# A change to a kernel

A Trainium2 kernel in raw Bass. Each change is traced through the code before it is run; then its result is given, and at the end why.

## The inputs

From the reference program:

~~~python
kernel_name = 'mk_flamingo_gated_d2_seqx_r4_7173f2'
~~~

The reference program's inputs, by name, type and shape:

~~~text
x: float32 [16, 128, 256]
ctx_1024: float32 [16, 128, 256]
mask_Bx1xS2_bk0: bool [16, 1, 128]
g_xattn: float32 [2]
g_ffn: float32 [2]
L0_ffn_Wg: float32 [256, 8]
L0_ffn_W_in: float32 [8, 256, 1024]
L0_ffn_W_out: float32 [8, 512, 256]
L1_xattn_Wq: float32 [256, 256]
L1_xattn_bq: float32 [256]
L1_xattn_Wk: float32 [256, 256]
L1_xattn_bk: float32 [256]
L1_xattn_Wv: float32 [256, 256]
L1_xattn_bv: float32 [256]
L1_ffn_gate_w: float32 [8, 256]
L1_ffn_w1: float32 [8, 256, 1024]
L1_ffn_w2: float32 [8, 1024, 256]
~~~

## The kernel

This version passes the check below. Parts that the changes do not touch are left out, as marked.

~~~python
import math
from contextlib import ExitStack
import numpy as np
import concourse.bass as bass
from concourse import mybir
ALU = mybir.AluOpType
ACT = mybir.ActivationFunctionType
AX = mybir.AxisListType
F32 = mybir.dt.float32
F32R = mybir.dt.float32r
BF16 = mybir.dt.bfloat16
I32 = mybir.dt.int32
U32 = mybir.dt.uint32
U8 = mybir.dt.uint8
P = 128
NB, S, D = 16, 128, 256
T = NB * S
DC = D // P
E, K = 8, 2
QB = 4
NQ = NB // QB
QN = QB * P
NG = K * NB
F0 = 512
F1 = 1024
CAP = math.ceil(K * T / E * 1.25)
CT = CAP // P
TILES0 = E * CT
PAIRS = (CT + 1) // 2
FULL1 = K * T // P
TILES1 = FULL1 + E - 1
NA = max(TILES0, TILES1 + 1)
HALF = CAP // 2
FB0 = F0 // P
FB1 = F1 // P
PIECES = 4
STEPS0 = 2 * FB0
LN_EPS = 1e-5
NEG = -1.0e30
WIN = DC * 2 * F0
WOUT0 = F0 // P * D
WOUT1 = F1 // P * D
SCALE = 1.0 / math.sqrt(D)
# ... lines 44 to 49 left out
CF_W = _at
CB = {"before": (0, P), "ones": (P, 2 * P)}
def constants():
    f = np.zeros((P, CF_W), np.float32)
    r = np.arange(P)
    def put(name, value):
        f[:, slice(*CF[name])] = value
# ... lines 57 to 60 left out
    put("reset", np.tile(np.arange(NG) > 0, E)[None, :])
# ... lines 62 to 71 left out
def build(nc, x, ctxt, mask, g_xattn, g_ffn, wg0, w_in, w_out, wq, bq, wk, bk, wvT, bv, wg1T, w1, w2, cf_d, out):
    with ExitStack() as ctx:
        def sb(name, shape, dt=F32):
            return ctx.enter_context(nc.sbuf_tensor(name, shape, dt))
        def sem(name):
            return ctx.enter_context(nc.semaphore(name))
        xn_rows = [nc.dram_tensor(f"xn_rows{layer}", [T, D], F32) for layer in (0, 1)]
        y_rows = [nc.dram_tensor(f"y_rows{layer}", [K * T + NA * P, D], F32) for layer in (0, 1)]
# ... lines 80 to 109 left out
        lg = sb("lg", [P, NB, E])
        pr = sb("pr", [P, NB, E])
# ... lines 112 to 135 left out
        def context_at(name, q):
            at = {"cT": (raw[:, WIN + WOUT0:WIN + WOUT0 + DC * QN], flat(ys[:, QB:2 * QB, :]))[q % 2],
                  "cT again": (raw[:, WIN + WOUT0:WIN + WOUT0 + DC * QN], flat(xT[:, :, :]),
                               flat(xn[:, 1]), flat(xT[:, :, :]))[q]}[name]
            return at.rearrange("p (c n) -> p c n", c=DC)
# ... lines 141 to 146 left out
        def psum(name):
            return ctx.enter_context(nc.psum_tensor(name, [P, 2, 512], F32))
        PA, PB, PC, PD = psum("PA"), psum("PB"), psum("PC"), psum("PD")
        def c(name):
            return cf[:, CF[name][0]:CF[name][1]]
        ident, decay = c("ident"), c("decay")
        before, ones_b = (cb[:, a:b] for a, b in (CB["before"], CB["ones"]))
        def tiles_of(pair):
            return range(2 * pair, min(2 * pair + 2, CT))
        def bank0(pair):
            return PB[:, pair % 2, 0:len(tiles_of(pair)) * D].rearrange("p (t c n) -> p t c n", c=DC, n=P)
        def pair_at(x, pair):
            at = tiles_of(pair)
            return x[:, :, at[0] * P:(at[-1] + 1) * P].rearrange("p c (t n) -> p t c n", n=P)
        def hid_at(h, s):
            half, fb = divmod(s, FB0)
            return h[:, fb * CAP + half * HALF:fb * CAP + (half + 1) * HALF]
        def place(n, q):
            return n + (q if n == 3 else 0)
        def xn3(q):
            return 0 if q == NQ - 2 else 1
        def yk(layer, q, k):
            if layer == 0:
                return ((ys[:, 0:QB, :], ys[:, QB:2 * QB, :]),
                        (xg[:, 2 * CT - QB:2 * CT, :], ring[:, 0:QB * D].rearrange("p (b d) -> p b d", b=QB)))[q % 2][k]
            rows = cx[:, :, :] if q < 2 else gT[:, :, :].rearrange("p c (b d) -> p (c b) d", d=D)
            return rows[:, (2 * (q % 2) + k) * QB:(2 * (q % 2) + k + 1) * QB, :]
        cf_in, cb_ready, g_in, small_in, mask_in = (sem(n) for n in ("cf_in", "cb_ready", "g_in", "small_in", "mask_in"))
        x_in = [sem(f"x_in{q}") for q in range(NQ)]
        ctx_in = [sem(f"ctx_in{q}") for q in range(NQ)]
        zero_ready, zero_out = sem("zero_ready"), sem("zero_out")
        sq_ready, ret_done, ret_used = sem("sq_ready"), sem("ret_done"), sem("ret_used")
        evac_ready, evac_done = sem("evac_ready"), sem("evac_done")
        v_ready = sem("v_ready")
        var_ready, sd_ready = sem("var_ready"), sem("sd_ready")
        coef_ready, xn0_ready, wide_ready, pad_ready = (sem(n) for n in (
            "coef_ready", "xn0_ready", "wide_ready", "pad_ready"))
        xn_ready, lg_done, tanh_ready = sem("xn_ready"), sem("lg_done"), sem("tanh_ready")
        xn_out0 = [sem("xn_out0a"), sem("xn_out0b")]
        xn_out1 = [sem("xn_out1a"), sem("xn_out1b")]
        chain = sem("dve_chain")
        e_arg, e_ready = sem("e_arg"), sem("e_ready")
        oh_ready, rank_done, map_ready, map_done = (sem(n) for n in ("oh_ready", "rank_done", "map_ready", "map_done"))
        oha_ready, part_ready, group_ready = sem("oha_ready"), sem("part_ready"), sem("group_ready")
        rows_ready = sem("rows_ready")
        win_in, wout_in = [[sem(f"{n}{layer}") for layer in (0, 1)] for n in ("win_in", "wout_in")]
        win_hi, win_lo, wout_hi, wout_lo = [[sem(f"{n}{layer}") for layer in (0, 1)] for n in (
            "win_hi", "win_lo", "wout_hi", "wout_lo")]
        g0_in = [sem(f"g0_in{s}") for s in range(2 * CT)]
        s0_out = [sem(f"s0_out{s}") for s in range(2 * CT)]
# ... lines 197 to 221 left out
        def early(t):
            return [t - 3] if 3 <= t < NQ else []
        def late(t):
            return {NQ: [NQ - 3, NQ - 2], NQ + 1: [NQ - 1]}.get(t, [])
# ... lines 226 to 230 left out
        VAR, COEF, XN = {}, {}, {}
# ... lines 232 to 236 left out
        for t in range(NQ + 2):
            first, last = ([(3, q) for q in quads] for quads in (early(t), late(t)))
            for order, norms in ((VAR, ((2, t), (3, t - 2))), (COEF, first + [(2, t)] + last),
                                 (XN, [(2, t)] + first + last)):
                for n, q in norms:
                    if 0 <= q < NQ:
                        order[n, q] = len(order) + 1
        def tiles(dram, row0, n):
            return dram[row0:row0 + n * P, :].rearrange("(b p) d -> p b d", p=P)
        TAB_EXPERT, TAB_SPLIT, TAB_LANDED, TAB_NUMBER = range(4)
# ... lines 247 to 250 left out
        def scores_at(q):
            return (PA[:, 0, :], PD[:, 1, :])[q % 2]
        def piece_in(n):
            at = (n % 2) * F1 + (n // 2) * 512
            return slice(at, at + 512)
        def piece_out(n):
            return slice(WIN + n * WOUT1 // PIECES, WIN + (n + 1) * WOUT1 // PIECES)
        def number(engine):
            return engine.value_load(tabi[0:1, TAB_NUMBER, 0:1], min_val=FULL1, max_val=TILES1)
        block = ctx.enter_context(nc.Block())
        @block.sync
        def _(sp):
# ... lines 263 to 280 left out
            def load(layer, wanted, first):
                src, n = ((w_in_v, w_out_v), (w1_v, w2_v))[layer][1 - first], (DC, (FB0, FB1)[layer])[1 - first]
                dst = raw[:, 0:WIN] if first else raw[:, WIN:WIN + (WOUT0, WOUT1)[layer]]
                sp.dma_start(dst.rearrange("p (c f) -> p c f", c=n), src[wanted])\
                    .then_inc((win_in if first else wout_in)[layer], 16)
            load(0, 0, False)
            sp.wait_ge(zero_ready, 1)
            for n in range(K * NQ):
                sp.dma_start(tiles(y_rows[0], n * QN, QB), ys[:, 0:QB, :]).then_inc(zero_out, 16)
            for q in range(NQ):
                sp.wait_ge(xn_ready, XN[1, q])
                sp.dma_start(tiles(xn_rows[0], q * QN, QB), xn[:, q % 2]).then_inc(xn_out0[q % 2], 16)
            sp.wait_ge(ret_done, NQ)
            load(0, 0, True)
# ... lines 295 to 300 left out
            def fetch(layer, q):
                for k in range(K):
                    sp.dma_start(yk(layer, q, k), tiles(y_rows[layer], k * T + q * QN, QB)).then_inc(y_in[q], 16)
            for hi, lo, first in ((win_hi[0], win_lo[0], True), (wout_hi[0], wout_lo[0], False)):
                sp.wait_ge(hi, (DC if first else 1) * E)
# ... lines 306 to 313 left out
            for q in range(NQ):
                sp.wait_ge(xn_ready, XN[3, q])
                sp.dma_start(tiles(xn_rows[1], q * QN, QB), xn[:, xn3(q)]).then_inc(xn_out1[xn3(q)], 16)
            sp.wait_ge(tab_ready, 1)
            with sp.Fori(0, TILES1) as j:
# ... lines 319 to 352 left out
            def gather0(e):
                for t in range(CT):
                    s = (e % 2) * CT + t
                    pool.indirect_dma_start(xg[:, s, :], None, xn_rows[0].ap(), bass.IndirectOffsetOnAxis(
                        ap=row_x[:, e * CT + t:e * CT + t + 1], axis=0)).then_inc(g0_in[s], 16)
            def scatter0(e):
                for t in range(CT):
                    s = (e % 2) * CT + t
                    pool.wait_ge(y0_evac, 2 + e * CT + t + 1)
                    pool.indirect_dma_start(y_rows[0].ap(), bass.IndirectOffsetOnAxis(
                        ap=row_y[:, e * CT + t:e * CT + t + 1], axis=0), ys[:, s, :], None).then_inc(s0_out[s], 16)
                    if e >= 1:
                        pool.wait_ge(s0_out[s - CT if s >= CT else s + CT], 16 * ((e + 1) // 2))
                        pool.sem_inc(ys0_free, 1)
            def group_part(layer):
                pool.wait_ge(oha_ready, layer + 1)
                pool.tensor_tensor(rhs_a[:, :, NA:2 * NA], oha[:, :, :],
                                   c("group1").unsqueeze(2).broadcast_to([P, NG, NA]), ALU.mult)\
                    .then_inc(group_ready, 1)
            def value_bias(q):
                pool.wait_ge(evac_done, EV1["v", q])
                v = vv[:, q * QB:(q + 1) * QB, :]
                pool.tensor_tensor(v, v, bvb[:, :].unsqueeze(1).broadcast_to([P, QB, D]), ALU.add)\
                    .then_inc(v_ready, 1)
# ... lines 377 to 390 left out
            def share(layer, q):
                pool.wait_ge(y_in[q], 32 * (layer + 1))
                n = q * QB + QB - 1
                rows = [yk(layer, q, k)[:, QB - 1, :] for k in range(K)]
                for k in range(K):
                    ins = pool.tensor_tensor(rows[k], rows[k], gates[layer][:, k * NB + n:k * NB + n + 1]
                                             .broadcast_to([P, D]), ALU.mult)
                for k in range(K):
                    ins.then_inc(pool_chain, 1)
                    pool.wait_ge(pool_chain, (layer * NQ + q) * K + k + 1)
                    ins = pool.tensor_tensor(xs[:, n, :], xs[:, n, :], rows[k], ALU.add)
                ins.then_inc(share_done, 1)
# ... lines 403 to 408 left out
            def gather1(j):
                pool.indirect_dma_start(xg[:, j % 2, :], None, xn_rows[1].ap(), bass.IndirectOffsetOnAxis(
                    ap=row_x[:, j:j + 1], axis=0)).then_inc(g1_in[j % 2], 16)
# ... lines 412 to 416 left out
            def scatter1(j):
                pool.wait_ge(y1_evac, 2 + j + 1)
                pool.indirect_dma_start(y_rows[1].ap(), bass.IndirectOffsetOnAxis(ap=row_y[:, j:j + 1], axis=0),
                                        ys[:, j % 2, :], None).then_inc(s1_out[j % 2], 16)
            def free1(j):
                pool.wait_ge(s1_out[j % 2], 16 * (j // 2 + 1))
                pool.sem_inc(ys1_free, 1)
            def ahead1(j):
                if j + 3 < TILES1:
                    pool.wait_ge(xt1_done, j + 2)
                    gather1(j + 3)
# ... lines 428 to 446 left out
        def _(act):
            act.wait_ge(g_in, 32)
            act.activation(tg[:, :], gts[:, :], ACT.Tanh).then_inc(tanh_ready, 1)
            act.wait_ge(cf_in, 16)
            def root(n, q):
                act.wait_ge(var_ready, VAR[n, q])
                m = place(n, q)
                act.activation(sd[:, m, :], mv[:, m, :, 1], ACT.Sqrt, bias=c("eps")).then_inc(sd_ready, 1)
            def normalise(n, q, dst):
                act.wait_ge(coef_ready, COEF[n, q])
                for b in range(QB):
                    ins = act.activation(dst[:, b, :], xs[:, q * QB + b, :], ACT.Identity,
                                         scale=rstd[:, place(n, q), b:b + 1], bias=nmr[:, place(n, q), b:b + 1])
                ins.then_inc(xn_ready if n else xn0_ready, 1)
            def keys_out(q):
                act.wait_ge(evac_ready, EV1["gT", q])
                for k in range(DC):
                    ins = act.activation(gT[:, k, q * QN:(q + 1) * QN], PC[:, k, :], ACT.Identity,
                                         bias=gbias[:, k:k + 1])
                ins.then_inc(evac_done, 1)
            def context_out(n, q):
                act.wait_ge(evac_ready, EV1[n, q])
                act.activation(context_at(n, q), PB[:, :, :], ACT.Copy).then_inc(evac_done, 1)
# ... lines 470 to 496 left out
            act.wait_ge(e_arg, 1)
            act.activation(pr[:, :, :], lg[:, :, :], ACT.Exp).then_inc(e_ready, 1)
            def values_out(q):
                act.wait_ge(evac_ready, EV1["v", q])
                act.activation(flat(vv[:, q * QB:(q + 1) * QB, :]), flat(PC[:, :, :]), ACT.Copy)\
                    .then_inc(evac_done, 1)
                act.wait_ge(evac_ready, EV1["bias", q])
                act.activation(bias_at[:, q * QN:(q + 1) * QN], PA[:, q % 2, :], ACT.Copy).then_inc(evac_done, 1)
            def part_part(layer):
                act.wait_ge(oha_ready, layer + 1)
                act.activation(rhs_a[:, :, 0:NA], oha[:, :, :], ACT.Copy, scale=c("part")).then_inc(part_ready, 1)
# ... lines 508 to 512 left out
            def win0(e, k):
                act.wait_ge(win_in[0], e * 16 + 16)
                act.activation(whi[:, k * 2 * F0:(k + 1) * 2 * F0], raw[:, k * 2 * F0:(k + 1) * 2 * F0], ACT.Copy)\
                    .then_inc(win_hi[0], 1)
            def wout0(e):
                act.wait_ge(wout_in[0], e * 16 + 16)
                act.activation(whi[:, WIN:WIN + WOUT0], raw[:, WIN:WIN + WOUT0], ACT.Copy).then_inc(wout_hi[0], 1)
            def xt0(e, pair):
                act.wait_ge(xt0_done, e * PAIRS + pair + 1)
                act.activation(pair_at(xhi, pair), bank0(pair), ACT.Copy).then_inc(xt0_hi, 1)
            def hid0(e, first=False):
                for s in range(STEPS0 + 1):
                    if s < STEPS0:
                        act.wait_ge(hid0_done, e * STEPS0 + s + 1)
                        act.wait_ge(h0_lo, e * STEPS0 + s + 1)
                        act.activation(ga[:, s % 4, :], (PA, PC)[s % 2][:, 0, 0:HALF], ACT.Gelu)\
                            .then_inc(gelu_done, 1)
                    if s >= 1:
                        act.wait_ge(hid0_used, e * STEPS0 + s + 2)
                        act.activation(hid_at(hhi, s - 1), ga[:, (s - 1) % 4, :], ACT.Copy).then_inc(h0_hi, 1)
                    if s == 1 and not first:
                        wout0(e)
            def evac0(par, e, tiles_now):
                for t in tiles_now:
                    act.wait_ge(y0_done, e * CT + t + 1)
                    act.wait_ge(ys0_free, e * CT + t + 1)
                    act.activation(ys[:, par * CT + t, :], PD[:, (par * CT + t) % 2, 0:D], ACT.Copy)\
                        .then_inc(y0_evac, 1)
            def out0(par, e):
                evac0(par, e, [0])
                win0(e + 1, 0)
                xt0(e + 1, 0)
                xt0(e + 1, 1)
                evac0(par, e, [1])
                win0(e + 1, 1)
                evac0(par, e, [2])
                xt0(e + 1, 2)
                evac0(par, e, range(3, CT))
# ... lines 551 to 564 left out
            evac0(1, E - 1, range(CT))
            def split1(arrived, count, done, pieces):
                act.wait_ge(arrived, count)
                for n in range(PIECES):
                    act.activation(whi[:, pieces(n)], raw[:, pieces(n)], ACT.Copy).then_inc(done, 1)
# ... lines 570 to 573 left out
            def rows_turned(n, q):
                act.wait_ge(evac2_ready, EV2[n, q])
                act.activation(xT[:, :, :], PB[:, :, :], ACT.Copy).then_inc(evac2_done, 1)
            def last_norm(q):
                if q >= 1:
                    act.wait_ge(xn_out1[1], 16 if q < NQ - 1 else 16 * (NQ - 2))
                normalise(3, q, xn[:, xn3(q)])
# ... lines 581 to 614 left out
            def landed(j):
                return act.value_load(tabi[0:1, TAB_LANDED, bass.ds(j, 1)], min_val=0, max_val=16 * (E + 1))
            def win1(j, count):
                with act.If(count > 0):
                    act.wait_ge(hid1_done, j * 2 + 1)
                    split1(win_in[1], count, win_hi[1], piece_in)
                with act.Else():
                    act.drain().then_inc(win_hi[1], PIECES)
            def wout1(j, count):
                with act.If(count > 0):
                    act.wait_ge(y1_done, j + 1)
                    split1(wout_in[1], count, wout_hi[1], piece_out)
                with act.Else():
                    act.drain().then_inc(wout_hi[1], PIECES)
            def xt1(par, j):
                act.wait_ge(xt1_done, j + 1)
                act.activation(xhi[:, par, 0:D], PB[:, par, 0:D], ACT.Copy).then_inc(xt1_hi, 1)
            def silu1(j):
                for f in range(2):
                    act.wait_ge(hid1_done, j * 2 + f + 2)
                    act.activation(h1[:, f * 512:(f + 1) * 512], PA[:, f, :], ACT.Silu).then_inc(silu_done, 1)
            def turn1(j):
                for n in range(2):
                    act.wait_ge(ht1_done, j * 2 + n + 1)
                    act.activation(hhi[:, n * 512:(n + 1) * 512], PC[:, n, :], ACT.Copy).then_inc(ht1_hi, 1)
            def step(par, j, more=2):
                of_j = landed(j)
                of_next = landed(j + 2) if more == 2 else None
                turn1(j)
                wout1(j, of_j)
                if more >= 1:
                    silu1(j + 1)
                if more >= 2:
                    win1(j + 2, of_next)
                    xt1(par, j + 2)
# ... lines 650 to 664 left out
        def _(dve):
            links = [0]
            def link(ins):
                links[0] += 1
                ins.then_inc(chain, 1)
                dve.wait_ge(chain, links[0])
            def norm_stats(n, q):
                for b in range(QB):
                    ins = dve.bn_stats(stats[:, b, :], xs[:, q * QB + b, :])
                link(ins)
                for b in range(QB):
                    ins = dve.bn_aggr(mv[:, place(n, q), b, :], stats[:, b, :])
                link(ins)
                dve.sem_inc(var_ready, 1)
            def coefs(n, q):
                dve.wait_ge(sd_ready, VAR[n, q])
                m = place(n, q)
                link(dve.reciprocal(rstd[:, m, :], sd[:, m, :]))
                link(dve.scalar_tensor_tensor(nmr[:, m, :], mv[:, m, :, 0], -1.0, rstd[:, m, :], ALU.mult, ALU.mult))
                dve.sem_inc(coef_ready, 1)
            for t in range(NQ + 2):
# ... lines 686 to 692 left out
                if 0 <= t - 1 < NQ:
# ... lines 694 to 696 left out
                    if q == 0:
                        dve.wait_ge(tanh_ready, 1)
                    rows = flat(xn0[q % 2])
                    link(dve.scalar_tensor_tensor(rows, rows, tg[:, 0:1], flat(PA[:, :, :]), ALU.mult, ALU.mult))
                    dve.sem_inc(ret_used, 1)
                    if t < NQ:
                        coefs(0, t)
                    xq = flat(xs[:, q * QB:(q + 1) * QB, :])
                    link(dve.tensor_tensor(xq, xq, rows, ALU.add))
                    norm_stats(1, q)
            link(dve.tensor_copy(cb[:, :], cf[:, CF["before"][0]:CF["ones"][1]]))
            dve.sem_inc(cb_ready, 1)
            def best_two(src):
                for b in range(NB):
                    ins = dve.max(top[:, b, :], src[:, b, :])
                link(ins)
                for b in range(NB):
                    ins = dve.max_index(topi[:, b, :], top[:, b, :], src[:, b, :])
                link(ins)
                link(dve.tensor_copy(eidx[:, :].rearrange("p (k b) -> p k b", k=K),
                                     topi[:, :, 0:K].rearrange("p b k -> p k b")))
                link(dve.tensor_tensor(oh[:, :, :], eidx[:, :].unsqueeze(1).broadcast_to([P, E, NG]),
                                       c("iota_e").unsqueeze(2).broadcast_to([P, E, NG]), ALU.is_equal))
                dve.sem_inc(oh_ready, 1)
            def ranks(layer):
                dve.wait_ge(rank_done, layer + 1)
                totals = PD[:, 1, E * NG:2 * E * NG]
                link(dve.tensor_tensor_scan(flat(incl[:, :, :]), c("reset"), totals, 0.0, ALU.mult, ALU.add))
                link(dve.tensor_tensor(flat(loc[:, :, :]), flat(incl[:, :, :]), totals, ALU.subtract))
                link(dve.tensor_tensor(flat(loc[:, :, :]), flat(loc[:, :, :]), PD[:, 1, 0:E * NG], ALU.add))
            def pick(dst):
                link(dve.tensor_tensor(flat(loc[:, :, :]), flat(loc[:, :, :]), flat(oh[:, :, :]), ALU.mult))
                link(dve.tensor_reduce(dst, loc[:, :, :].rearrange("p e g -> p g e"), AX.X, ALU.add))
            def invert(layer, slot):
                link(dve.tensor_copy(smi[:, 0, :], slot))
                link(dve.tensor_scalar(smi[:, 1, :], smi[:, 0, :], P - 1, None, ALU.bitwise_and))
                link(dve.tensor_scalar(smi[:, 2, :], smi[:, 0, :], 7, None, ALU.arith_shift_right))
                link(dve.tensor_copy(sm[:, 6, :], smi[:, 1, :]))
                link(dve.tensor_copy(sm[:, 7, :], smi[:, 2, :]))
                link(dve.tensor_tensor(oha[:, :, :], sm[:, 7, :].unsqueeze(2).broadcast_to([P, NG, NA]),
                                       c("iota_a").unsqueeze(1).broadcast_to([P, NG, NA]), ALU.is_equal))
                dve.sem_inc(oha_ready, 1)
                link(dve.tensor_tensor(ohb[:, :, :], sm[:, 6, :].unsqueeze(2).broadcast_to([P, NG, P]),
                                       c("iota").unsqueeze(1).broadcast_to([P, NG, P]), ALU.is_equal))
                dve.sem_inc(map_ready, 1)
                dve.wait_ge(map_done, layer + 1)
                part, group = PD[:, 0, 128:128 + NA], PD[:, 0, 128 + NA:128 + 2 * NA]
                link(dve.tensor_copy(inv[:, 0, :], group))
                link(dve.scalar_tensor_tensor(inv[:, 1, :], inv[:, 0, :], float(P), part, ALU.mult, ALU.add))
                link(dve.scalar_tensor_tensor(inv[:, 2, :], inv[:, 1, :], float(-P), c("trash"), ALU.add,
                                              ALU.subtract))
                link(dve.scalar_tensor_tensor(inv[:, 3, :], inv[:, 0, :], 1.0, inv[:, 2, :], ALU.min, ALU.mult))
                link(dve.tensor_tensor(row_y[:, :], inv[:, 3, :], c("trash"), ALU.add))
                link(dve.tensor_scalar(row_x[:, :], row_y[:, :], T - 1, None, ALU.bitwise_and))
                dve.sem_inc(rows_ready, 1)
            def over_e(ap):
                return ap.unsqueeze(2).broadcast_to([P, NB, E])
            dve.wait_ge(lg_done, 1)
            logits = PD[:, 0, 0:NB * E].rearrange("p (b e) -> p b e", e=E)
            link(dve.tensor_reduce(rr[:, 0, :], logits, AX.X, ALU.max))
            link(dve.tensor_tensor(lg[:, :, :], logits, over_e(rr[:, 0, :]), ALU.subtract))
            dve.sem_inc(e_arg, 1)
            dve.wait_ge(e_ready, 1)
            link(dve.tensor_reduce(rr[:, 2, :], pr[:, :, :], AX.X, ALU.add))
            link(dve.reciprocal(rr[:, 3, :], rr[:, 2, :]))
            link(dve.tensor_tensor(pr[:, :, :], pr[:, :, :], over_e(rr[:, 3, :]), ALU.mult))
            best_two(pr)
            ranks(0)
            pick(sm[:, 0, :])
            link(dve.tensor_scalar(sm[:, 1, :], sm[:, 0, :], float(CAP), float(64 * P), ALU.is_ge, ALU.mult))
            link(dve.tensor_tensor(sm[:, 2, :], sm[:, 1, :], sm[:, 0, :], ALU.add))
            link(dve.scalar_tensor_tensor(sm[:, 3, :], eidx[:, :], float(CAP), sm[:, 2, :], ALU.mult, ALU.add))
            dve.wait_ge(zero_out, 16 * K * NQ)
            invert(0, sm[:, 3, :])
            link(dve.tensor_scalar(sm[:, 4, :], sm[:, 0, :], float(CAP), None, ALU.is_lt))
            link(dve.tensor_tensor(sm[:, 5, :].rearrange("p (k b) -> p k b", k=K),
                                   top[:, :, 0:K].rearrange("p b k -> p k b"),
                                   sm[:, 4, :].rearrange("p (k b) -> p k b", k=K), ALU.mult))
            link(dve.tensor_tensor(rr[:, 0, :], sm[:, 5, 0:NB], sm[:, 5, NB:NG], ALU.add))
            link(dve.tensor_scalar(rr[:, 2, :], rr[:, 0, :], 1e-9, None, ALU.max))
            link(dve.reciprocal(rr[:, 3, :], rr[:, 2, :]))
            link(dve.tensor_scalar(rr[:, 3, :], rr[:, 3, :], tg[:, 2:3], None, ALU.mult))
            for k in range(K):
                ins = dve.tensor_tensor(gates[0][:, k * NB:(k + 1) * NB], sm[:, 5, k * NB:(k + 1) * NB], rr[:, 3, :],
                                        ALU.mult)
            link(ins)
            dve.sem_inc(gates_ready, 1)
            def pad(q):
                dve.wait_ge(evac_done, EV1["bias", q])
                at = bias_at[:, q * QN:(q + 1) * QN]
                dve.scalar_tensor_tensor(at, mask8[:, q * QN:(q + 1) * QN], NEG, at, ALU.mult, ALU.add)\
                    .then_inc(pad_ready, 1)
# ... lines 789 to 791 left out
            def win0(e, k):
                dve.wait_ge(win_hi[0], e * DC + k + 1)
                at = slice(k * 2 * F0, (k + 1) * 2 * F0)
                dve.tensor_tensor(wlo[:, at], raw[:, at], whi[:, at].bitcast(F32), ALU.subtract)\
                    .then_inc(win_lo[0], 1)
            def wout0(e):
                dve.wait_ge(wout_hi[0], e + 1)
                at = slice(WIN, WIN + WOUT0)
                dve.tensor_tensor(wlo[:, at], raw[:, at], whi[:, at].bitcast(F32), ALU.subtract)\
                    .then_inc(wout_lo[0], 1)
            def xt0(e, pair):
                dve.wait_ge(xt0_hi, e * PAIRS + pair + 1)
                dve.tensor_tensor(pair_at(xlo, pair), bank0(pair), pair_at(xhi, pair).bitcast(F32), ALU.subtract)\
                    .then_inc(xt0_lo, 1)
            def hid0(e, first=False):
                for s in range(STEPS0 + 1):
                    if s < STEPS0:
                        dve.wait_ge(gelu_done, e * STEPS0 + s + 1)
                        dve.tensor_tensor(ga[:, s % 4, :], ga[:, s % 4, :], (PA, PC)[s % 2][:, 1, 0:HALF],
                                          ALU.mult).then_inc(hid0_used, 1)
                    if s >= 1:
                        dve.wait_ge(h0_hi, e * STEPS0 + s)
                        dve.tensor_tensor(hid_at(hlo, s - 1), ga[:, (s - 1) % 4, :],
                                          hid_at(hhi, s - 1).bitcast(F32), ALU.subtract).then_inc(h0_lo, 1)
                    if s == 2 and not first:
                        wout0(e)
            def out0(e):
                win0(e + 1, 0)
                xt0(e + 1, 0)
                xt0(e + 1, 1)
                win0(e + 1, 1)
                xt0(e + 1, 2)
# ... lines 824 to 836 left out
            hid0(E - 1)
            def low(dst, src, hi):
                return dve.tensor_tensor(dst, src, hi.bitcast(F32), ALU.subtract)
            def split1(before_it, hi_done, done, pieces):
                for n in range(PIECES):
                    dve.wait_ge(hi_done, before_it + n + 1)
                    low(wlo[:, pieces(n)], raw[:, pieces(n)], whi[:, pieces(n)]).then_inc(done, 1)
            def combine(layer, q):
                dve.wait_ge(y_in[q], 32 * (layer + 1))
                for k in range(K):
                    for b in range(QB - 1):
                        n = q * QB + b
                        ins = dve.scalar_tensor_tensor(xs[:, n, :], yk(layer, q, k)[:, b, :],
                                                       gates[layer][:, k * NB + n:k * NB + n + 1], xs[:, n, :],
                                                       ALU.mult, ALU.add)
                    link(ins)
                dve.wait_ge(share_done, layer * NQ + q + 1)
            split1(0, win_hi[1], win_lo[1], piece_in)
            for t in range(NQ + 2):
                if t < NQ:
                    combine(0, t)
                    dve.sem_inc(yk_used, 1)
                if t < NQ:
                    norm_stats(2, t)
                for q in early(t):
                    coefs(3, q)
                if t < NQ:
                    coefs(2, t)
                if 0 <= t - 1 < NQ:
# ... lines 866 to 879 left out
                        ins = dve.scalar_tensor_tensor(xb, PC[:, b // 2, (b % 2) * D:(b % 2 + 1) * D],
                                                       att[:, q % 2, 3, b:b + 1], xb, ALU.mult, ALU.add)
                    link(ins)
                    dve.sem_inc(pv_used, 1)
                    norm_stats(3, q)
                for q in late(t):
                    coefs(3, q)
                if t + 2 in (2, 3):
                    pad(t + 2)
            dve.wait_ge(lg_done, 2)
            link(dve.tensor_copy(lg[:, :, :], logits))
            best_two(lg)
            ranks(1)
            link(dve.tensor_scalar(tei[:, 0, :], incl[:, :, NG - 1], float(P - 1), None, ALU.add))
            link(dve.tensor_scalar(tei[:, 1, :], tei[:, 0, :], 7, None, ALU.arith_shift_right))
            link(dve.tensor_copy(te[:, 0, :], tei[:, 1, :]))
            link(dve.tensor_tensor_scan(te[:, 1, :], c("ones")[:, 0:E], te[:, 0, :], 0.0, ALU.mult, ALU.add))
            link(dve.tensor_tensor(te[:, 2, :], te[:, 1, :], te[:, 0, :], ALU.subtract))
            link(dve.tensor_scalar(te[:, 3, :], te[:, 2, :], float(P), None, ALU.mult))
            link(dve.tensor_tensor(loc[:, :, :], loc[:, :, :], te[:, 3, :].unsqueeze(2).broadcast_to([P, E, NG]),
                                   ALU.add))
# ... lines 901 to 928 left out
            def landed(j):
                return dve.value_load(tabi[0:1, TAB_LANDED, bass.ds(j, 1)], min_val=0, max_val=16 * (E + 1))
            def win1(j, new):
                with dve.If(new > 0):
                    split1(j * PIECES + PIECES, win_hi[1], win_lo[1], piece_in)
                with dve.Else():
                    dve.drain().then_inc(win_lo[1], PIECES)
            def wout1(j, new):
                with dve.If(new > 0):
                    split1(j * PIECES + PIECES, wout_hi[1], wout_lo[1], piece_out)
                with dve.Else():
                    dve.drain().then_inc(wout_lo[1], PIECES)
            def xt1(par, j):
                dve.wait_ge(xt1_hi, j + 1)
                low(xlo[:, par, 0:D], PB[:, par, 0:D], xhi[:, par, 0:D]).then_inc(xt1_lo, 1)
            def evac1(par, j):
                dve.wait_ge(y1_done, j + 2)
                dve.wait_ge(ys1_free, j + 1)
                dve.tensor_copy(ys[:, par, :], PD[:, par, 0:D]).then_inc(y1_evac, 1)
            def step(par, j, more=True, last=True):
                of_j = landed(j)
# ... lines 950 to 952 left out
                for n in range(2):
                    dve.wait_ge(ht1_hi, j * 2 + n + 1)
                    at = slice(n * 512, (n + 1) * 512)
                    low(hlo[:, at], PC[:, n, :], hhi[:, at]).then_inc(ht1_lo, 1)
                wout1(j, of_j)
                if more:
                    win1(j + 2, of_next)
                    xt1(par, j + 2)
            needed = number(dve)
            dve.sem_inc(xt1_lo, 2)
            dve.sem_inc(ht1_lo, 2)
            dve.sem_inc(y1_evac, 2)
            dve.sem_inc(ys1_free, 2)
            split1(0, wout_hi[1], wout_lo[1], piece_out)
            win1(0, landed(0))
            xt1(0, 0)
            xt1(1, 1)
            win1(1, landed(1))
            step(0, 0, last=False)
            with dve.Fori(0, FULL1 // 2 - 1) as i:
                for par in (1, 0):
                    step(par, i * 2 + 2 - par)
            step(1, FULL1 - 1)
            evac1(1, FULL1 - 1)
            for j in range(FULL1, TILES1):
                with dve.If(needed > j):
                    step(j % 2, j, more=j + 2 < TILES1, last=False)
                    evac1(j % 2, j)
            for q in range(NQ):
                combine(1, q)
                dve.sem_inc(fin_ready, 1)
        @block.tensor
        def _(pe):
            def turn(src):
                for k in range(DC):
                    for b in range(QB):
                        mm = pe.transpose(PB[:, k, b * P:(b + 1) * P], src[:, b, k * P:(k + 1) * P], ident)
                return mm
            def product(dst, lhs, rhs):
                for k, (a, b) in enumerate(zip(lhs, rhs)):
                    mm = pe.matmul(dst, a, b, start=(k == 0), stop=(k == len(lhs) - 1))
                return mm
            def router(layer, q):
                for b in range(QB):
                    mm = product(PD[:, 0, (q * QB + b) * E:(q * QB + b + 1) * E],
                                 [xT[:, k, b * P:(b + 1) * P] for k in range(DC)],
                                 [wg[:, layer, k, :] for k in range(DC)])
                if q == NQ - 1:
                    mm.then_inc(lg_done, 1)
            pe.wait_ge(cf_in, 16)
            def retention(q):
                pe.wait_ge(sq_ready, q + 1)
                if q >= 1:
                    pe.wait_ge(ret_used, q)
                for n in range(2):
                    mm = pe.matmul(PA[:, n, :], decay, flat(cx2[:, q % 2, 2 * n:2 * n + 2, :]), start=True, stop=True)
                mm.then_inc(ret_done, 1)
            def weights():
                pe.wait_ge(small_in, 16 * 8)
                pe.wait_ge(wide_ready, 1)
                w_q, w_k = wqkv[:, 0], wqkv[:, 1]
                at = [slice(k * P, (k + 1) * P) for k in range(DC)]
                for k in range(DC):
                    product(PC[:, k, 0:D], [w_k[:, m, at[k]] for m in range(DC)], [w_q[:, m, :] for m in range(DC)])
                    product(PD[:, 1, at[k]], [w_k[:, m, at[k]] for m in range(DC)],
                            [bq_wide[:, m, :] for m in range(DC)])
                product(PD[:, 1, DC * P:DC * P + P], [bq_wide[:, m, :] for m in range(DC)] + [ident],
                        [bk_wide[:, m, :] for m in range(DC)] + [c("causal")])
                for k in range(DC):
                    mm = product(PD[:, 1, DC * P + P + k:DC * P + P + k + 1], [w_q[:, m, at[k]] for m in range(DC)],
                                 [bqk[:, 1, m:m + 1] for m in range(DC)])
                mm.then_inc(evac_ready, 1)
            def context(n, q):
                pe.wait_ge(ctx_in[q], 16)
                if n == "cT" and q >= 1:
                    pe.wait_ge(evac_done, EV1["xT", q - 3] if q >= 3 else EV1["cT", q - 1])
                elif n == "cT again":
                    pe.wait_ge(evac_done, EV1[n, q] - 1)
                turn(cx[:, q * QB:(q + 1) * QB, :]).then_inc(evac_ready, 1)
            def keys(q):
                pe.wait_ge(evac_done, max(EV1["cT", q], EV1["w", 0], EV1.get(("gT", q - 1), 0)))
                cT = context_at("cT", q)
                for m in range(DC):
                    mm = product(PC[:, m, :], [wkqT[:, k, m * P:(m + 1) * P] for k in range(DC)],
                                 [cT[:, k, :] for k in range(DC)])
                mm.then_inc(evac_ready, 1)
            def values(q):
                pe.wait_ge(evac_done, EV1["cT again", q])
                cT = context_at("cT again", q)
                for b in range(QB):
                    mm = product(PC[:, b // 2, (b % 2) * D:(b % 2 + 1) * D],
                                 [cT[:, k, b * P:(b + 1) * P] for k in range(DC)],
                                 [wqkv[:, 2, k, :] for k in range(DC)])
                mm.then_inc(evac_ready, 1)
                if q == 0:
                    pe.wait_ge(ret_used, NQ)
                product(PA[:, q % 2, :], [u_wide[:, k, :] for k in range(DC)] + [ident],
                        [cT[:, k, :] for k in range(DC)] +
                        [c("causal").unsqueeze(1).broadcast_to([P, QB, S])]).then_inc(evac_ready, 1)
            for t in range(NQ + 2):
                if t < NQ:
                    context("cT", t)
                    retention(t)
                if t == 0:
                    weights()
                if t >= 2:
                    q = t - 2
                    pe.wait_ge(xn_ready, XN[1, q])
                    if t < NQ:
                        pe.wait_ge(evac_done, EV1["cT", t])
                    else:
                        pe.wait_ge(evac_done, EV1["xT", q - 1])
                    turn(xn[:, q % 2]).then_inc(evac_ready, 1)
                if t < NQ:
                    keys(t)
                if t >= 2:
                    pe.wait_ge(evac_done, EV1["xT", t - 2])
                    router(0, t - 2)
            def ranks(layer):
                pe.wait_ge(oh_ready, layer + 1)
                pe.matmul(PD[:, 1, 0:E * NG], before, flat(oh[:, :, :]), start=True, stop=True)
                pe.matmul(PD[:, 1, E * NG:2 * E * NG], ones_b, flat(oh[:, :, :]), start=True, stop=True)\
                    .then_inc(rank_done, 1)
            def invert(layer):
                for ready in (map_ready, part_ready, group_ready):
                    pe.wait_ge(ready, layer + 1)
                for g in range(NG):
                    mm = pe.matmul(PD[:, 0, 128:128 + 2 * NA], ohb[:, g, :], rhs_a[:, g, :], start=(g == 0),
                                   stop=(g == NG - 1))
                mm.then_inc(map_done, 1)
            context("cT again", 0)
            pe.wait_ge(cb_ready, 1)
            ranks(0)
            values(0)
            context("cT again", 1)
            invert(0)
            values(1)
            def exact(dst, lhs_hi, lhs_lo, rhs_hi, rhs_lo, first=True, last=True):
                n = len(lhs_hi)
                for k in range(n):
                    for a, b in ((lhs_hi, rhs_hi), (lhs_hi, rhs_lo), (lhs_lo, rhs_hi)):
                        mm = pe.matmul(dst, a[k], b[k], start=(first and k == 0 and a is lhs_hi and b is rhs_hi),
                                       stop=(last and k == n - 1 and a is lhs_lo))
                return mm
            def xt0(i, par, e, pair):
                if pair == 2:
                    pe.wait_ge(xt0_lo, e * PAIRS + 1)
                for t in tiles_of(pair):
                    s = par * CT + t
                    pe.wait_ge(g0_in[s], i * 16 + 16)
                    for k in range(DC):
                        mm = pe.transpose(bank0(pair)[:, t % 2, k, :], xg[:, s, k * P:(k + 1) * P], ident)
                mm.then_inc(xt0_done, 1)
# ... lines 1106 to 1118 left out
            def out0(par, e, tiles_now):
                for t in tiles_now:
                    pe.wait_ge(wout_lo[0], e + 1)
                    steps = FB0 if (t + 1) * P <= HALF else STEPS0
                    pe.wait_ge(h0_lo, e * STEPS0 + steps + 4)
                    pe.wait_ge(y0_evac, e * CT + t + 1)
                    exact(PD[:, (par * CT + t) % 2, 0:D],
                          *([h[:, f * CAP + t * P:f * CAP + (t + 1) * P] for f in range(FB0)] for h in (hhi, hlo)),
                          *([w[:, WIN + f * D:WIN + (f + 1) * D] for f in range(FB0)] for w in (whi, wlo)))\
                        .then_inc(y0_done, 1)
            def expert0(i, par, e):
                hid0(i, par, e)
                out0(par, e, [0])
                xt0(i + par, 1 - par, e + 1, 0)
                xt0(i + par, 1 - par, e + 1, 1)
                out0(par, e, [1, 2])
                xt0(i + par, 1 - par, e + 1, 2)
                out0(par, e, range(3, CT))
# ... lines 1137 to 1143 left out
            hid0(E // 2 - 1, 1, E - 1)
            out0(1, E - 1, range(CT))
            pe.wait_ge(hid0_used, E * STEPS0 + 2)
            for q in range(2, NQ):
                context("cT again", q)
                values(q)
            def last_turn(q):
                pe.wait_ge(xn_ready, XN[3, q])
                turn(xn[:, xn3(q)]).then_inc(evac2_ready, 1)
            def last_router(q):
                pe.wait_ge(evac2_done, EV2["xT3", q])
                router(1, q)
            for t in range(NQ + 2):
                if t <= NQ:
                    for q in early(t - 1):
                        last_router(q)
                if t < NQ:
                    pe.wait_ge(xn_ready, XN[2, t])
                    turn(xn[:, 0]).then_inc(evac2_ready, 1)
                if 0 <= t - 1 < NQ:
# ... lines 1164 to 1167 left out
                    for b in range(QB):
                        mm = pe.transpose(PA[:, 1, b * S:(b + 1) * S], prb[:, b, :], ident)
                    mm.then_inc(evac2_ready, 1)
                if t < NQ:
# ... lines 1172 to 1200 left out
            def xt1(i, par, j):
                pe.wait_ge(g1_in[par], i * 16 + 16)
                pe.wait_ge(xt1_lo, j + 1)
                for k in range(DC):
                    mm = pe.transpose(PB[:, par, k * P:(k + 1) * P], xg[:, par, k * P:(k + 1) * P], ident)
                mm.then_inc(xt1_done, 1)
            def hid1(par, j):
                pe.wait_ge(xt1_lo, j + 3)
                for f in range(2):
                    pe.wait_ge(win_lo[1], (j + 1) * PIECES + 2 * f + 2)
                    pe.wait_ge(silu_done, j * 2 + f + 1)
                    exact(PA[:, f, :], *([v[:, par, k * P:(k + 1) * P] for k in range(DC)] for v in (xhi, xlo)),
                          *([w[:, k * F1 + f * 512:k * F1 + (f + 1) * 512] for k in range(DC)] for w in (whi, wlo)))\
                        .then_inc(hid1_done, 1)
            def turn1(j):
                for n in range(2):
                    pe.wait_ge(silu_done, j * 2 + n + 3)
                    pe.wait_ge(ht1_lo, j * 2 + n + 1)
                    for b in range(4):
                        f = n * 4 + b
                        mm = pe.transpose(PC[:, n, b * P:(b + 1) * P], h1[:, f * P:(f + 1) * P], ident)
                    mm.then_inc(ht1_done, 1)
            def out1(par, j):
                pe.wait_ge(ht1_lo, j * 2 + 4)
                pe.wait_ge(y1_evac, j + 1)
                per = FB1 // PIECES
                for n in range(PIECES):
                    pe.wait_ge(wout_lo[1], (j + 1) * PIECES + n + 1)
                    mm = exact(PD[:, par, 0:D], *([h[:, f * P:(f + 1) * P] for f in range(n * per, (n + 1) * per)]
                                                  for h in (hhi, hlo)),
                               *([w[:, WIN + f * D:WIN + (f + 1) * D] for f in range(n * per, (n + 1) * per)]
                                 for w in (whi, wlo)), first=n == 0, last=n == PIECES - 1)
                mm.then_inc(y1_done, 1)
# ... lines 1234 to 1255 left out
def flat(ap):
    return ap.rearrange("p a b -> p (a b)")
def kernel(**inputs):
# ... lines 1259 to 1262 left out
    def give(name, a):
        a = np.ascontiguousarray(a)
        arrays[name] = a
        args.append(nc.dram_tensor(name, a.shape, mybir.dt.from_np(a.dtype), kind="ExternalInput").ap())
# ... lines 1267 to 1277 left out
    out = nc.dram_tensor("out", (NB, S, D), F32, kind="ExternalOutput").ap()
# ... lines 1279 to 1282 left out
~~~

## The check

Each version is built for the chip and then run in the instruction-level simulator with its race detector on. The run must end, and the outputs must be finite and agree with the reference within bounds. A version can fail by a data race, a semaphore race, a deadlock, NaN or inf, wrong values, a read of memory that it has not written, or a refusal by the build. The simulator fills memory that was never written with NaN and refuses most reads of bytes that still belong to an earlier tile.

## Change 1, to the kernel above

~~~diff
--- before.py
+++ after.py
@@ -181,7 +181,8 @@
         var_ready, sd_ready = sem("var_ready"), sem("sd_ready")
         coef_ready, xn0_ready, wide_ready, pad_ready = (sem(n) for n in (
             "coef_ready", "xn0_ready", "wide_ready", "pad_ready"))
-        xn_ready, lg_done, tanh_ready = sem("xn_ready"), sem("lg_done"), sem("tanh_ready")
+        xn_ready, lg_done, lg_used, tanh_ready = (sem(n) for n in (
+            "xn_ready", "lg_done", "lg_used", "tanh_ready"))
         xn_out0 = [sem("xn_out0a"), sem("xn_out0b")]
         xn_out1 = [sem("xn_out1a"), sem("xn_out1b")]
         chain = sem("dve_chain")
@@ -706,13 +707,14 @@
                     norm_stats(1, q)
             link(dve.tensor_copy(cb[:, :], cf[:, CF["before"][0]:CF["ones"][1]]))
             dve.sem_inc(cb_ready, 1)
-            def best_two(src):
-                for b in range(NB):
+            def best_two(src, tiles):
+                for b in tiles:
                     ins = dve.max(top[:, b, :], src[:, b, :])
                 link(ins)
-                for b in range(NB):
+                for b in tiles:
                     ins = dve.max_index(topi[:, b, :], top[:, b, :], src[:, b, :])
                 link(ins)
+            def one_hots():
                 link(dve.tensor_copy(eidx[:, :].rearrange("p (k b) -> p k b", k=K),
                                      topi[:, :, 0:K].rearrange("p b k -> p k b")))
                 link(dve.tensor_tensor(oh[:, :, :], eidx[:, :].unsqueeze(1).broadcast_to([P, E, NG]),
@@ -739,6 +741,8 @@
                 link(dve.tensor_tensor(ohb[:, :, :], sm[:, 6, :].unsqueeze(2).broadcast_to([P, NG, P]),
                                        c("iota").unsqueeze(1).broadcast_to([P, NG, P]), ALU.is_equal))
                 dve.sem_inc(map_ready, 1)
+                if layer == 1:
+                    split1(0, wout_hi[1], wout_lo[1], piece_out)
                 dve.wait_ge(map_done, layer + 1)
                 part, group = PD[:, 0, 128:128 + NA], PD[:, 0, 128 + NA:128 + 2 * NA]
                 link(dve.tensor_copy(inv[:, 0, :], group))
@@ -760,7 +764,8 @@
             link(dve.tensor_reduce(rr[:, 2, :], pr[:, :, :], AX.X, ALU.add))
             link(dve.reciprocal(rr[:, 3, :], rr[:, 2, :]))
             link(dve.tensor_tensor(pr[:, :, :], pr[:, :, :], over_e(rr[:, 3, :]), ALU.mult))
-            best_two(pr)
+            best_two(pr, range(NB))
+            one_hots()
             ranks(0)
             pick(sm[:, 0, :])
             link(dve.tensor_scalar(sm[:, 1, :], sm[:, 0, :], float(CAP), float(64 * P), ALU.is_ge, ALU.mult))
@@ -852,7 +857,15 @@
                     link(ins)
                 dve.wait_ge(share_done, layer * NQ + q + 1)
             split1(0, win_hi[1], win_lo[1], piece_in)
+            def choose(q):
+                dve.wait_ge(lg_done, q + 2)
+                quad = slice(q * QB, (q + 1) * QB)
+                link(dve.tensor_copy(lg[:, quad, :], logits[:, quad, :]))
+                dve.sem_inc(lg_used, 1)
+                best_two(lg, range(q * QB, (q + 1) * QB))
             for t in range(NQ + 2):
+                if t == NQ + 1:
+                    choose(0)
                 if t < NQ:
                     combine(0, t)
                     dve.sem_inc(yk_used, 1)
@@ -886,9 +899,9 @@
                     coefs(3, q)
                 if t + 2 in (2, 3):
                     pad(t + 2)
-            dve.wait_ge(lg_done, 2)
-            link(dve.tensor_copy(lg[:, :, :], logits))
-            best_two(lg)
+            for q in range(1, NQ):
+                choose(q)
+            one_hots()
             ranks(1)
             link(dve.tensor_scalar(tei[:, 0, :], incl[:, :, NG - 1], float(P - 1), None, ALU.add))
             link(dve.tensor_scalar(tei[:, 1, :], tei[:, 0, :], 7, None, ALU.arith_shift_right))
@@ -963,7 +976,6 @@
             dve.sem_inc(ht1_lo, 2)
             dve.sem_inc(y1_evac, 2)
             dve.sem_inc(ys1_free, 2)
-            split1(0, wout_hi[1], wout_lo[1], piece_out)
             win1(0, landed(0))
             xt1(0, 0)
             xt1(1, 1)
@@ -983,6 +995,9 @@
                 dve.sem_inc(fin_ready, 1)
         @block.tensor
         def _(pe):
+            def busy(n):
+                for _ in range(n):
+                    pe.transpose(PD[:, 0, 384:512], ident, ident)
             def turn(src):
                 for k in range(DC):
                     for b in range(QB):
@@ -993,11 +1008,13 @@
                     mm = pe.matmul(dst, a, b, start=(k == 0), stop=(k == len(lhs) - 1))
                 return mm
             def router(layer, q):
+                if layer == 1 and q >= 1:
+                    pe.wait_ge(lg_used, q)
                 for b in range(QB):
                     mm = product(PD[:, 0, (q * QB + b) * E:(q * QB + b + 1) * E],
                                  [xT[:, k, b * P:(b + 1) * P] for k in range(DC)],
                                  [wg[:, layer, k, :] for k in range(DC)])
-                if q == NQ - 1:
+                if layer == 1 or q == NQ - 1:
                     mm.then_inc(lg_done, 1)
             pe.wait_ge(cf_in, 16)
             def retention(q):
@@ -1029,6 +1046,8 @@
                 elif n == "cT again":
                     pe.wait_ge(evac_done, EV1[n, q] - 1)
                 turn(cx[:, q * QB:(q + 1) * QB, :]).then_inc(evac_ready, 1)
+                if n == "cT again":
+                    busy(6)
             def keys(q):
                 pe.wait_ge(evac_done, max(EV1["cT", q], EV1["w", 0], EV1.get(("gT", q - 1), 0)))
                 cT = context_at("cT", q)
@@ -1066,6 +1085,8 @@
                 if t < NQ:
                     keys(t)
                 if t >= 2:
+                    if t >= NQ:
+                        busy(6)
                     pe.wait_ge(evac_done, EV1["xT", t - 2])
                     router(0, t - 2)
             def ranks(layer):
@@ -1150,6 +1171,8 @@
             def last_turn(q):
                 pe.wait_ge(xn_ready, XN[3, q])
                 turn(xn[:, xn3(q)]).then_inc(evac2_ready, 1)
+                if q >= 1:
+                    busy(6)
             def last_router(q):
                 pe.wait_ge(evac2_done, EV2["xT3", q])
                 router(1, q)
~~~

### Trace

1. Hunks in order.
 - Semaphores: `lg_used` is added beside `lg_done`.
 - DVE `best_two` takes a tile range; `one_hots` is split off it.
 - DVE `invert`: for layer 1, `split1(0, wout_hi[1], ...)` moves between the `map_ready` increment and the `map_done` wait. It is removed from its later place.
 - Layer 0 calls `best_two(pr, range(NB))`, then `one_hots()`.
 - DVE `choose(q)`: waits `lg_done` q+2, copies logits from PD bank 0, increments `lg_used`. It is called for 0 at t == NQ+1 and for 1..3 after the loop.
 - PE `busy(n)`: fp32 transposes into `PD[:, 0, 384:512]`.
 - PE `router` for layer 1 waits `lg_used` and increments `lg_done` each quad.
 - `busy(6)` is called after each "cT again" turn, before the layer 0 router at t >= NQ, and in `last_turn` for q >= 1.

2. `lg_done` counts. Layer 0 increments once, at q = 3, giving 1. Layer 1 quads give 2, 3, 4, 5. `choose(0)` waits 2, `choose(1)` waits 3, `choose(3)` waits 5. No other increments can meet those waits early, because the router queue is in order and its matmuls complete in order. The counts agree.

3. Could `lg_used` deadlock? `router(1, 1)` waits 1, which `choose(0)` gives at DVE t = 5. `choose(0)` waits for `router(1, 0)`. On the PE that router runs at t = 4 through `early(3) = [0]`, and it has no `lg_used` wait. DVE iteration t = 4 needs the attention of q = 2, and the printed top of PE iteration 4 routes only quad 0, so quad 1 does not block it there. Quads 1 to 3 are routed in omitted lines. `router(1, 2)` waits 2 from `choose(1)`, which runs after the DVE loop and waits `lg_done` 3. No cycle shows in the printed lines.

4. Data of `choose`. Quad 0 writes `lg[:, 0:4]`, then `max` into `top[:, 0..3]` and `max_index` into `topi`. Each stage has a `link`, which the Trainium skill's VectorE page makes necessary for a same-engine read after write. The quads cover 0..15 before `one_hots()` reads all of `topi`. In layer 0 the same instructions run in the same order. The values hold.

5. The moved `split1`. The closure name is defined before `invert(1, ...)` is called, so Python resolves it. It waits `wout_hi[1]` 1..4 and increments `wout_lo[1]` four times, before the loop uses them. ACT's placement of the matching split is omitted, and so is any aliasing between `wlo` and the one-hot buffers. Nothing printed contradicts the move.

6. Is the `busy` operand legal, and does it overwrite anything? Columns 384:512 of one bank are 512 bytes. Logits use 0:128. NA = max(40, 40) = 40, so the map uses 128:208, and layer 0 outputs use 0:256. No live bytes overlap. The transpose's bit clear covers the bank, but `busy` is called only between complete groups: `product` and the map's 32-matmul group are not interrupted. Values are safe.

7. What about the bank? The Trainium skill's PSUM page says a TensorE write and a VectorE or ScalarE read in one bank and quadrant collide even at disjoint columns, with wrong data in the reader. So each `busy` needs ordering against every engine that reads PD bank 0.

8. First site, layer 0. After `router(0, 3)` gives `lg_done` 1, the PE runs `context("cT again", 0)`. Its waits are `ctx_in[0]` at 16 and `evac_done` at `EV1[n, q] - 1`. Then come eight transposes into PB and six into PD bank 0. On DVE, `lg_done` 1 releases `tensor_reduce(rr[:, 0, :], logits, ...)` and `tensor_tensor(lg[:, :, :], logits, ...)`, both reading PD bank 0. Does the `evac_done` wait order them? It names the evacuation before "cT again" 0. The EV1 table is omitted, but the routers already needed `EV1["xT", 3]`, and the logits readers signal only through `e_arg`, to ACT. No printed PE wait before this `busy` covers `e_arg`, and the first PE wait that follows the reads is `oh_ready` in `ranks(0)`, after `busy`. The eight PB transposes may take longer than the two short reads, but duration is no order.

9. The `busy(6)` before the layer 0 router at t = 4 and 5 precedes `lg_done`, so the logits readers are held off. No DVE read of bank 0 is due yet. This site closes.

10. `context("cT again", 1)`, with `busy`, follows `ranks(0)`, which waited for `oh_ready` after the logits reads. DVE then reads PD bank 1 for the ranks. Its bank 0 map read waits `map_done` from the later `invert(0)`. This site closes.

11. `context("cT again", 2)` follows `out0(1, 7, range(5))`. Tile t = 3 goes to bank (5+3) % 2 = 0, and ACT reads it in `evac0`. Tile 4 waits `y0_evac` >= 7*5+4+1 = 40. With the start offset of 2 that `scatter0` shows, this is 38 evacuations, meaning tiles 0..2 of expert 7. Tile 3's read is unconfirmed. The following waits are `hid0_used`, `ctx_in` and `evac_done`. The last is for the evacuation before this turn, and no printed line ties it to `evac0`. `busy` then writes bank 0, so a second unordered pair is likely.

12. `last_turn(1)`. It waits `xn_ready` for `XN[3, 1]`, turns into PB, then `busy` writes PD bank 0. DVE at t = 5 runs `choose(0)`, gated only by `lg_done` 2, which `router(1, 0)` gave earlier on the PE. The copy of `logits[:, 0:4, :]` and those transposes have no wait between them. The new `lg_used` wait guards exactly this bank hazard, since quads use disjoint columns, but it sits in `router`, after `busy`. The same holds for `last_turn(3)` against a `choose` if its omitted place follows a router.

13. Weighing. Semaphore counts, one-hots, coverage and values hold on the printed lines. The fault met first is the layer 0 `busy` in PD bank 0 against DVE's logits reads, followed by the same pattern with ACT's last evacuation and with `choose(0)`. None is ordered by a printed wait. The lack of ordering is plain, while actual overlap depends on the schedule. The forecast is a PSUM bank conflict reported as a data race. The remaining doubt is whether omitted waits or the detector's treatment of disjoint columns spare it.

Verdict before the run: it fails with a data race (chance of passing: 30 in 100).

### Result

The version failed with a data race.

~~~text
PsumBankConflict: PSUM bank conflict (core 0): DVE READ(PD) and the earlier PE WRITE(PD) both use PSUM bank 6, partitions 0-31, and nothing orders them: the earlier instruction is PE instruction #161 and engine DVE is only synchronized with PE instructions through #147.
Prior Instruction I-4180 :  PE Matmult out=[dt.float32@PD_set+384:[[1024, 128], [1, 128]]] in=[dt.float32@cf_set:[[1146, 128], [1, 128]], dt.float32@cf_set:[[1146, 128], [1, 128]]] start_tensor_calc=True stop_tensor_calc=True is_transpose=True tile_size=(128, 128) tile_position=(0, 0) 
Current Instruction I-2491 : DVE TensorReduce wait:S[lg_done]>=1 out=[dt.float32@rr_set:[[64, 128], [1, 16]]] in=[dt.float32@PD_set:[[1024, 128], [8, 16], [1, 8]]] op=AluOpType.max axis=AxisListType.X  update:S[dve_chain]++1
~~~

## Trying a fix

Step 8 found it: PE #161 is a `busy` transpose after the first "cT again" turn, while the DVE `tensor_reduce` on `lg_done` 1 is synchronized only through #147. Steps 11 and 12 name the same slip. Those sites need an idle bank: PC, already evacuated at each.

~~~diff
--- before.py
+++ after.py
@@ -996,7 +996,7 @@
         @block.tensor
         def _(pe):
-            def busy(n):
+            def busy(n, dst):
                 for _ in range(n):
-                    pe.transpose(PD[:, 0, 384:512], ident, ident)
+                    pe.transpose(dst, ident, ident)
             def turn(src):
                 for k in range(DC):
@@ -1048,5 +1048,5 @@
                 turn(cx[:, q * QB:(q + 1) * QB, :]).then_inc(evac_ready, 1)
                 if n == "cT again":
-                    busy(6)
+                    busy(6, PC[:, 0, 0:P])
             def keys(q):
                 pe.wait_ge(evac_done, max(EV1["cT", q], EV1["w", 0], EV1.get(("gT", q - 1), 0)))
@@ -1087,5 +1087,5 @@
                 if t >= 2:
                     if t >= NQ:
-                        busy(6)
+                        busy(6, PD[:, 0, 384:512])
                     pe.wait_ge(evac_done, EV1["xT", t - 2])
                     router(0, t - 2)
@@ -1173,5 +1173,5 @@
                 turn(xn[:, xn3(q)]).then_inc(evac2_ready, 1)
                 if q >= 1:
-                    busy(6)
+                    busy(6, PC[:, 0, 0:P])
             def last_router(q):
                 pe.wait_ge(evac2_done, EV2["xT3", q])
~~~

The `evac_done` wait likely covers all earlier PC evacuations, and `hid0_used` covers the expert reads. `XN[3, q]` for q >= 1 follows DVE's last attention read of PC. The remaining site precedes `lg_done`. No count changes. The risks are a use of PC in omitted lines, and the moved `split1`, whose ACT partner and buffer aliasing are not printed and which the first fault may have hidden. Passing is more likely than not. Chance of passing: 74 in 100.

The patched version failed with a data race.

~~~text
PsumBankConflict: PSUM bank conflict (core 0): DVE READ(PC) and the earlier PE WRITE(PC) both use PSUM bank 4, partitions 0-31, and nothing orders them: the earlier instruction is PE instruction #1751 and engine DVE is only synchronized with PE instructions through #1737. Two engines may not access one 2048-byte PSUM bank within the same 32-partition quadrant at the same time, reads included and whether or not their bytes overlap (here partitions 0-127 on PE and 0-127 on DVE): the bank is one single-ported RAM per partition and the hardware does not arbitrate. On trn2 the NEFF runs to completion and NRT reports TRAINIUM_NC_ERROR_TYPE_PSUM_COLLISION (NRT_EXEC_COMPLETED_WITH_ERR, code 1004), a colliding read can return corrupted data and a colliding Activation or DVE write is mostly dropped; measured for every pairing of a PE write, an Activation read or write and a DVE read or write in one block, clean across quadrants and across banks. Order the two with a semaphore wait, or put them on different banks. (neuron-cc's scheduler fences such pairs, in a pass concourse does not run; Tile 
~~~

### A second try, on top of the first

The first fault is gone. The first try's cause was right, but its patch fell short in `last_turn`. The message, cut at its end, has DVE reading PC after PE #1751, synchronized only through #1737: fourteen instructions, the eight transposes of `turn` and six of `busy`. The order `((2, t), (3, t - 2))` puts `norm_stats(3, 3)`, and the attention read of PC before it, at DVE t = 5. `late(4)` publishes `XN[3, 1]` and `XN[3, 2]` at t = 4. So `last_turn(1)` may overwrite PC before quad 3 is read. A bank with no pending reader is needed. PA bank 1 holds only the probability transposes. PE likely waited for their evacuation before the last value product, #1737 at the latest. PD bank 0 would meet `choose(0)` again.

~~~diff
--- before.py
+++ after.py
@@ -1173,5 +1173,5 @@
                 turn(xn[:, xn3(q)]).then_inc(evac2_ready, 1)
                 if q >= 1:
-                    busy(6, PC[:, 0, 0:P])
+                    busy(6, PA[:, 1, 0:P])
             def last_router(q):
                 pe.wait_ge(evac2_done, EV2["xT3", q])
~~~

The value product of quad 3 needs its transposed probabilities out of PA bank 1, so reads there should be complete before `last_turn(1)`. The next printed use of PA is `hid1`, written by PE itself and read after `hid1_done`. The "cT again" sites ran clean with PC. No count changes. An omitted reader of PA bank 1, or a later fault around the moved `split1`, remains possible. A pass is more likely. Chance of passing: 80 in 100.

The patched version passed the check.

The run confirms that the detector finds no unordered pair when `busy` writes PC at the "cT again" sites, PD bank 0 before the layer 0 router and PA bank 1 in `last_turn`; the patched version was not run on a chip. It cures both reported faults, keeps all three `busy` sites and adds no wait. The first try's "`XN[3, q]` for q >= 1 follows DVE's last attention read of PC" is false for q = 1 and 2, and so is its "already evacuated at each" for those two turns. That PA bank 1 is drained rests on left-out lines.

## Why change 1 failed

The rule is in both the messages and the Trainium skill's PSUM page: a TensorE write and a VectorE read in one bank and quadrant conflict even at disjoint columns. Before the change, nothing wrote PD bank 0 between the release of the logits reads and their end; the PE's next writes to PD wait for `oh_ready`.

The second fault came from the first patch and was not in the change. A semaphore count orders a bank's readers only if they precede the increment that reaches it. `XN[3, 1]` and `XN[3, 2]` are reached after the attention read of quad 2 but not that of quad 3. PC then held value products still to be read, so the `busy` columns 0:128 could also overwrite results, beyond the conflict over the bank.

A chip could be harmed too. That page says an overlap raises `PSUM_COLLISION` and mostly gives the reader wrong data. Whether the two overlap in time was not run.

The trace in hindsight. Step 8 decided it, and it matches the first reported pair.

Recounted: NA is 40 and the map columns are 128:208; tile 3 of expert 7 is in bank (5 + 3) % 2 = 0; the `y0_evac` wait of 40 less the offset of 2 leaves 38.

The first result settles the doubt about disjoint columns: the detector goes by bank. Steps 11 and 12 stay likely, not run. The patched version has neither pair, since those `busy` calls now write PC and PA bank 1. Step 11 rested on the left-out EV1 table, step 12 on the left-out placement of `last_turn`, and step 5 on ACT's left-out split; the passing run bears step 5 out.

To carry over. When filler TensorE work is added to keep the array busy, check for each call site that every VectorE and ScalarE access to the PSUM bank and 32-partition quadrants it writes is ordered with it by a wait; unused columns in that bank give no protection.
